# A change to a kernel

A Trainium2 kernel in raw Bass. Each change is traced through the code before it is run; then its result is given, and at the end why.

## The inputs

From the reference program:

~~~python
kernel_name = 'mk_sandwich_d1_jaxref_r4_83e46d'
_drawn_inputs = setup_inputs
def setup_inputs(seed: int=0):
    np.random.seed(seed)
    _w = jnp.asarray
    def _L0_attn_setup():
        import jax, jax.numpy as jnp
        import numpy as np
        D_MODEL = 256
        NUM_HEADS = 16
        HEAD_DIM = D_MODEL // NUM_HEADS
        key = jax.random.key(seed)
        ks = jax.random.split(key, 5)
        B, S = (1, 1024)
        scale = 0.02
        return {'x': jax.random.normal(ks[0], (B, S, D_MODEL), dtype=jnp.float32), 'w_q': jax.random.normal(ks[1], (D_MODEL, D_MODEL), dtype=jnp.float32) * scale, 'w_k': jax.random.normal(ks[2], (D_MODEL, D_MODEL), dtype=jnp.float32) * scale, 'w_v': jax.random.normal(ks[3], (D_MODEL, D_MODEL), dtype=jnp.float32) * scale, 'w_o': jax.random.normal(ks[4], (D_MODEL, D_MODEL), dtype=jnp.float32) * scale}
    _L0_attn_in = _L0_attn_setup()
    def _L0_ffn_setup():
        import jax, jax.numpy as jnp
        import numpy as np
        DIM = 256
        def _reference_tuple_inner(x, W_r, W_k, W_v, mu_r, mu_k):
            B, T, C = x.shape
            x_prev = jnp.concatenate([jnp.zeros((B, 1, C), x.dtype), x[:, :-1, :]], axis=1)
            xr = mu_r * x + (1.0 - mu_r) * x_prev
            xk = mu_k * x + (1.0 - mu_k) * x_prev
            r = jax.nn.sigmoid(jnp.einsum('btc,dc->btd', xr, W_r))
            k = jnp.einsum('btc,dc->btd', xk, W_k)
            k_act = jnp.square(jax.nn.relu(k))
            out = r * jnp.einsum('btc,dc->btd', k_act, W_v)
            new_state = x[:, -1, :]
            return (out, new_state)
        key = jax.random.key(seed)
        ks = jax.random.split(key, 6)
        B, T, C = (8, 512, DIM)
        x = jax.random.normal(ks[0], (B, T, C), dtype=jnp.float32)
        s = 1.0 / np.sqrt(C)
        W_r = jax.random.uniform(ks[1], (C, C), jnp.float32, -s, s)
        W_k = jax.random.uniform(ks[2], (C, C), jnp.float32, -s, s)
        W_v = jax.random.uniform(ks[3], (C, C), jnp.float32, -s, s)
        mu_r = jax.random.uniform(ks[4], (C,), jnp.float32)
        mu_k = jax.random.uniform(ks[5], (C,), jnp.float32)
        return {'x': x, 'W_r': W_r, 'W_k': W_k, 'W_v': W_v, 'mu_r': mu_r, 'mu_k': mu_k}
    _L0_ffn_in = _L0_ffn_setup()
    _d = {'L0_attn_x': _L0_attn_in['x'], 'L0_attn_w_q': _L0_attn_in['w_q'], 'L0_attn_w_k': _L0_attn_in['w_k'], 'L0_attn_w_v': _L0_attn_in['w_v'], 'L0_attn_w_o': _L0_attn_in['w_o'], 'L0_ffn_W_r': _L0_ffn_in['W_r'], 'L0_ffn_W_k': _L0_ffn_in['W_k'], 'L0_ffn_W_v': _L0_ffn_in['W_v'], 'L0_ffn_mu_r': _L0_ffn_in['mu_r'], 'L0_ffn_mu_k': _L0_ffn_in['mu_k']}
    _x0 = _d['L0_attn_x']
    _d['L0_attn_x'] = jax.random.normal(jax.random.fold_in(jax.random.key(seed), 1), (8, 1024, 256), dtype=_x0.dtype)
    del _x0
    return _d
def setup_inputs(seed=0):
    import zlib
    import numpy as np
    out = dict(_drawn_inputs(seed))
    spreads = {}
    factors = {}
    for name, (base, spread) in spreads.items():
        noise = np.random.default_rng([zlib.crc32(name.encode()), seed]).standard_normal(out[name].shape)
        drawn = base * np.exp(spread * noise) if base else spread * noise
        out[name] = jnp.asarray(drawn.astype(out[name].dtype))
    for name, factor in factors.items():
        out[name] = (out[name] * factor).astype(out[name].dtype)
    return out
~~~

## The kernel

This version passes the check below.

~~~python
from contextlib import ExitStack
import concourse.bass as bass
import numpy as np
from concourse import mybir
F32 = mybir.dt.float32
F32R = mybir.dt.float32r
BF16 = mybir.dt.bfloat16
I32 = mybir.dt.int32
ALU = mybir.AluOpType
ACT = mybir.ActivationFunctionType
AX = mybir.AxisListType
B, S, D, H = 8, 1024, 256, 16
EPS = 1e-5
SCALE = 0.25
RANGE = 40.0
STEPS, RATE = 31.0, 0.6
ONES2 = float(np.array([0x3F803F80], np.uint32).view(np.float32)[0])
Q_RUNS = ((0, 0, 3), (3, 0, 2), (5, 0, 1))
K_RUNS = ((0, 0, 2), (2, 0, 2), (4, 0, 1), (5, 2, 1))
W_NAMES = ("wq", "wk", "wv", "wo", "wkf", "wvf", "wr")
class Engine:
    def __init__(self, sem):
        self.sem, self.n, self.queue = sem, 0, []
    def op(self, fn, *waits):
        self.n += 1
        self.queue.append((fn, waits, self.sem, 1))
        return (self.sem, self.n)
    def last(self):
        return (self.sem, self.n)
    def quiet(self, fn, *waits):
        self.queue.append((fn, waits, None, 0))
    def dma(self, fn, counter, *waits):
        counter[1] += 16
        self.queue.append((fn, waits, counter[0], 16))
        return (counter[0], counter[1])
def sandwich_kernel(nc, x, wpack, consts, out):
    with ExitStack() as ctx:
        def sb(name, shape, dt=F32):
            return ctx.enter_context(nc.sbuf_tensor(name, shape, dt))
        def sem(name):
            return ctx.enter_context(nc.semaphore(name))
        WH = sb("WH", [128, 7, 2, 256], F32R)
        WL = sb("WL", [128, 7, 2, 256], F32R)
        ident = sb("ident", [128, 128])
        mask = sb("mask", [128, 128])
        mu = sb("mu", [128, 4])
        ones = sb("ones", [128, 1])
        half = sb("half", [128, 8])
        xA = sb("xA", [128, 8, 256])
        xB = [sb(f"xB{i}", [128, 4, 256]) for i in range(2)]
        xnT = [sb(f"xnT{i}", [128, 2, 1024], F32R) for i in range(2)]
        A = sb("A", [128, 1024])
        Bf = [sb(f"B{i}", [128, 1024], F32R) for i in range(2)]
        C = [sb(f"C{i}", [128, 1024], F32R) for i in range(2)]
        Z = sb("Z", [128, 2, 516])
        CC = sb("CC", [128, 4, 256])
        On = [sb(f"On{i}", [128, 512]) for i in range(2)]
        parts = [[sb(f"p{i}{j}", [128, 512], BF16) for j in range(3)] for i in range(2)]
        parts.append([CC[:, :, :].rearrange("p t c -> p (t c)").bitcast(BF16)[:, j * 512:j * 512 + 512]
                      for j in range(3)])
        parts.append([Z[:, :, :].rearrange("p a b -> p (a b)").bitcast(BF16)[:, j * 512:j * 512 + 512]
                      for j in range(3)])
        scratch = [sb(f"scratch{i}", [128, 512]) for i in range(3)]
        QS = [sb(f"QS{i}", [99, 4, 1024], BF16) for i in range(4)]
        KS = [sb(f"KS{i}", [99, 4, 1024], BF16) for i in range(4)]
        PT = [sb(f"PT{i}", [128, 4, 512]) for i in range(2)]
        V = [sb(f"V{i}", [128, 8, 16, 17]) for i in range(2)]
        st = sb("st", [128, 8, 6])
        mv = sb("mv", [128, 8, 2])
        ve = sb("ve", [128, 8])
        rs1 = sb("rs1", [128, 8])
        sth = sb("sth", [128, 4, 6])
        mvh = sb("mvh", [128, 4, 2])
        veh = sb("veh", [128, 4])
        rsh = sb("rsh", [128, 4])
        rec = sb("rec", [128, 2, 16])
        gsm = sb("gsm", [128, 8])
        carry = sb("carry", [128, 2])
        flag = sb("flag", [1, 1], I32)
        mx = sb("mx", [128, 32])
        PS = [ctx.enter_context(nc.psum_tensor(f"S{i}", [128, 2, 512], F32)) for i in range(2)]
        PO = [ctx.enter_context(nc.psum_tensor(f"O{i}", [128, 512], F32)) for i in range(2)]
        PM = [ctx.enter_context(nc.psum_tensor(f"M{i}", [128, 512], F32)) for i in range(2)]
        pe, act, dve, pool = (Engine(sem(f"s_{n}")) for n in ("pe", "act", "dve", "pool"))
        sp = Engine(None)
        s_const = [sem("s_const"), 0]
        s_w = [[sem(f"s_w{i}"), 0] for i in range(4)]
        s_xa = [[sem(f"s_xa{i}"), 0] for i in range(2)]
        s_xb = [[sem(f"s_xb{i}"), 0] for i in range(2)]
        s_out = [[sem(f"s_out{i}"), 0] for i in range(2)]
        s_qk = [[sem(f"s_qk{i}"), 0] for i in range(4)]
        s_scr = [[sem(f"s_scr{i}"), 0] for i in range(4)]
        scr = nc.dram_tensor("scr", [2, 16, 3, 16, 1024], BF16, kind="Internal").ap()
        stored, scr_read = {}, {}
        g_pe, g_dve, g_sp = sem("g_pe"), sem("g_dve"), sem("g_sp")
        state = {"xA_read": None, "qk_read": None, "ln1": [None, None]}
        x_here = {}
        def load_xa(b):
            for g in range(2):
                x_here[b, g] = sp.dma(lambda e, g=g: e.dma_start(
                    xA[:, 4 * g:4 * g + 4, :], x[b, g * 512:g * 512 + 512, :].rearrange("(t p) c -> p t c", p=128)),
                    s_xa[g], state["xA_read"])
        load_xa(0)
        sp.dma(lambda e: e.dma_start(ident[:, :], consts[:, 0:128]), s_const)
        sp.dma(lambda e: e.dma_start(mask[:, :], consts[:, 128:256]), s_const)
        c_here = sp.dma(lambda e: e.dma_start(mu[:, :], wpack[:, 3584:3588]), s_const)
        stage = {}
        xb_flat = [xB[i][:, :, :].rearrange("p t c -> p (t c)") for i in range(2)]
        for dst, names in ((A, ("wq", "wk")), (xb_flat[0], ("wv", "wo")), (xb_flat[1], ("wkf", "wvf")),
                           (On[0], ("wr",))):
            n = W_NAMES.index(names[0])
            tok = sp.dma(lambda e, dst=dst, n=n, k=len(names): e.dma_start(
                dst[:, 0:512 * k], wpack[:, 512 * n:512 * (n + k)]), s_w[n // 2])
            for k, name in enumerate(names):
                stage[name] = (dst[:, 512 * k:512 * k + 512], tok)
        pool.op(lambda e: e.memset(ones[:, :], 1.0))
        half_set = pool.op(lambda e: e.memset(half[:, :], -0.5))
        rows_set = {}
        def shift_rows(i):
            t = pool.op(lambda e: e.memset(KS[i][96:99, :, :].bitcast(F32), ONES2), pool.last())
            rows_set[i] = pool.op(lambda e: e.memset(QS[i][96:99, :, :].bitcast(F32), 0.0), t)
        for i in range(2):
            v_ones = dve.op(lambda e, i=i: e.memset(V[i][:, :, :, 16:17], 1.0))
        for i in range(2):
            po_set = dve.op(lambda e, i=i: e.memset(PO[i][:, :], 1.0))
        misc_free = [[], []]
        turn = [0]
        def misc():
            k = turn[0] % 2
            turn[0] += 1
            return k, PM[k], misc_free[k]
        scratch_free = [[], [], []]
        lent = [0]
        def borrow():
            k = lent[0] % 3
            lent[0] += 1
            return k, scratch[k], scratch_free[k]
        copier = ["act"]
        def copy(dst, src, *waits):
            if copier[0] == "act":
                return act.op(lambda e: e.activation(dst, src, ACT.Copy), *waits)
            return dve.op(lambda e: e.tensor_copy(dst, src), *waits)
        def products(o, lhs, rhs, c, first):
            for n, (i, j) in enumerate(((0, 0), (0, 1), (1, 0))):
                fn = lambda e, i=i, j=j, n=n: e.matmul(o, lhs(i), rhs(j), start=(c == 0 and n == 0),
                                                       stop=(c == 1 and n == 2))
                if c == 1 and n == 2:
                    return pe.op(fn)
                pe.quiet(fn, *(first if n == 0 else ()))
            return None
        def weight(name, c, cols=slice(0, 256)):
            n = W_NAMES.index(name)
            return lambda i: (WH, WL)[i][:, n, c, cols]
        v_ready = {}
        v_read = {}
        qk_ready = {}
        quad_done = {}
        part_read = [[], [], [], []]
        xnt_ready = {}
        ln1_r = {}
        def ln1_stats(b, g):
            ts = range(4 * g, 4 * g + 4)
            toks = [dve.op(lambda e, t=t: e.bn_stats(st[:, t, :], xA[:, t, :]), x_here[b, g]) for t in ts]
            for t, k in zip(ts, toks):
                d = dve.op(lambda e, t=t: e.bn_aggr(mv[:, t, :], st[:, t, :]), k)
            cols = slice(4 * g, 4 * g + 4)
            p = pool.op(lambda e, cols=cols: e.tensor_scalar(ve[:, cols], mv[:, cols, 1], EPS, None, ALU.add),
                        d)
            ln1_r[g] = pool.op(lambda e, cols=cols: e.tensor_tensor(rs1[:, cols], ve[:, cols], half[:, cols],
                                                                    ALU.pow), p, half_set)
        def ln1_norm(b, g):
            for t in range(4 * g, 4 * g + 4):
                d = dve.op(lambda e, t=t: e.tensor_scalar(xA[:, t, :], xA[:, t, :], mv[:, t, 0:1],
                                                          rs1[:, t:t + 1], ALU.subtract, ALU.mult), ln1_r[g])
            state["ln1"][g] = d
        def p_turn(b, c, g):
            def run():
                k, m, free = misc()
                for t in range(4):
                    fn = lambda e, t=t: e.transpose(m[:, t * 128:t * 128 + 128],
                                                    xA[:, 4 * g + t, c * 128:c * 128 + 128], ident[:, :])
                    if t < 3:
                        pe.quiet(fn, state["ln1"][g], c_here, *free)
                    else:
                        p = pe.op(fn)
                cols = slice(g * 512, g * 512 + 512)
                d = copy(xnT[0][:, c, cols], m[:, :], p, state["qk_read"])
                d = dve.op(lambda e: e.tensor_tensor(xnT[1][:, c, cols], m[:, :], xnT[0][:, c, cols].bitcast(F32),
                                                     ALU.subtract), d)
                misc_free[k] = [d]
                xnt_ready[b, c, g] = d
                state["xA_read"] = p
            return run
        def p_qk(b, i, mt, n):
            def run():
                k, m, free = misc()
                cols = slice(n * 512, n * 512 + 512)
                for c in range(2):
                    if c:
                        yield
                    p = products(m[:, :], weight(("wq", "wk")[i], c, slice(mt * 128, mt * 128 + 128)),
                                 lambda j, c=c: xnT[j][:, c, cols], c,
                                 (xnt_ready[b, 0, n], xnt_ready[b, 1, n], split_of["wk"], *free))
                state["qk_read"] = p
                s, r, s_free = borrow()
                u = i if (b, mt, n) != (0, 0, 1) else 2 + i
                hi, mid, lo = parts[u]
                d = copy(hi[:, :], m[:, :], p, *part_read[u])
                d = dve.op(lambda e: e.tensor_tensor(r[:, :], m[:, :], hi[:, :], ALU.subtract), d, *s_free)
                misc_free[k] = [d]
                d = dve.op(lambda e: e.tensor_copy(mid[:, :], r[:, :]), d)
                q = pool.op(lambda e: e.tensor_tensor(lo[:, :], r[:, :], mid[:, :], ALU.subtract), d,
                            rows_set.get(3))
                scratch_free[s] = [q]
                for j in range(3):
                    tok = sp.dma(lambda e, j=j: e.dma_start(scr[i, 8 * mt:8 * mt + 8, j, :, cols],
                                                            parts[u][j][:, :]), s_scr[u],
                                 d, q, *scr_read.get(mt, []))
                part_read[u] = [tok]
                stored.setdefault((b, mt), {})[u] = tok
            return run
        def p_v(b, g):
            def run():
                k, m, free = misc()
                for t in range(2):
                    if t:
                        yield
                    for c in range(2):
                        rows = slice((2 * g + t) * 128, (2 * g + t) * 128 + 128)
                        p = products(m[:, t * 256:t * 256 + 256], lambda i, c=c, rows=rows: xnT[i][:, c, rows],
                                     weight("wv", c), c, (xnt_ready[b, 0, g // 2], xnt_ready[b, 1, g // 2],
                                                          split_of["wv"], *free))
                d = copy(
                    V[b % 2][:, 2 * g:2 * g + 2, :, 0:16],
                    m[:, :].rearrange("p (t h r) -> p t h r", t=2, h=16), p, v_read.get(b - 2), v_ones)
                misc_free[k] = [d]
                v_ready[b, g] = d
                state["qk_read"] = p
            return run
        def spread(b, qd):
            waits = [*stored[b, qd // 2].values(), quad_done.get((b - 1, qd))]
            for i, (dst, runs) in enumerate(((QS, Q_RUNS), (KS, K_RUNS))):
                for slot, j, n in runs:
                    tok = sp.dma(lambda e, i=i, dst=dst, slot=slot, j=j, n=n: e.dma_start(
                        dst[qd][16 * slot:16 * (slot + n), :, :],
                        scr[i, 4 * qd:4 * qd + 4, j:j + n, :, :].rearrange("h j r n -> (j r) h n")),
                        s_qk[qd], *waits)
            qk_ready[b, qd] = tok
            scr_read[qd // 2] = (scr_read.get(qd // 2, []) + [tok])[-2:]
        C32 = sb("C32", [32, 3, 128], BF16)
        R32 = sb("R32", [32, 2, 128])
        g_d2 = sem("g_d2")
        rows_ready = {}
        gen = [0]
        last_exp = {}
        def maxima(b, qd):
            n = gen[0]
            gen[0] += 1
            exps = list(last_exp.values())
            here = qk_ready[b, qd]
            def on_pe(e):
                for w_ in exps + [here, rows_set[qd]]:
                    e.wait_ge(w_[0], w_[1])
                for u in range(32):
                    j, qt = u // 8, u % 8
                    if u >= 2:
                        e.wait_ge(g_dve, 36 * n + u - 1)
                    for kh in range(2):
                        ins = e.matmul(PS[u % 2][:, kh, :], QS[qd][0:96, j, qt * 128:qt * 128 + 128],
                                       KS[qd][0:96, j, kh * 512:kh * 512 + 512], start=True, stop=True)
                    ins.then_inc(g_pe, 1)
                e.wait_ge(g_dve, 36 * n + 32)
                e.transpose(PS[0][0:32, 0, 0:128], mx[:, 0:32], ident[:, :]).then_inc(g_pe, 1)
                e.wait_ge(g_dve, 36 * n + 36)
                e.wait_ge(g_sp, 48 * (n + 1))
            rows = C32
            tmp = R32
            def on_dve(e):
                for u in range(32):
                    e.wait_ge(g_pe, 33 * n + u + 1)
                    if u == 0 and n:
                        e.wait_ge(g_pe, 33 * n)
                    e.tensor_reduce(mx[:, u:u + 1], PS[u % 2][:, :, :], AX.XY, ALU.max).then_inc(g_dve, 1)
                e.wait_ge(g_pe, 33 * n + 33)
                if n:
                    e.wait_ge(g_sp, 48 * n)
                e.tensor_scalar(tmp[:, 0, :], PS[0][0:32, 0, 0:128], -1.0, None, ALU.mult).then_inc(g_dve, 1)
                e.wait_ge(g_dve, 36 * n + 33)
                e.tensor_copy(rows[:, 0, :], tmp[:, 0, :]).then_inc(g_dve, 1)
                e.wait_ge(g_dve, 36 * n + 34)
                e.tensor_tensor(tmp[:, 1, :], tmp[:, 0, :], rows[:, 0, :], ALU.subtract)\
                    .then_inc(g_dve, 1)
                e.wait_ge(g_dve, 36 * n + 35)
                e.tensor_copy(rows[:, 1, :], tmp[:, 1, :]).then_inc(g_dve, 1)
                e.wait_ge(g_dve, 36 * n + 36)
                e.tensor_tensor(rows[:, 2, :], tmp[:, 1, :], rows[:, 1, :], ALU.subtract)\
                    .then_inc(g_d2, 1)
            def on_sp(e):
                e.wait_ge(g_d2, n + 1)
                e.wait_ge(rows_set[qd][0], rows_set[qd][1])
                for t in range(3):
                    e.dma_start(QS[qd][96 + t:97 + t, :, :].rearrange("a j (q n) -> a (j q) n", n=128),
                                rows[:, t, :]).then_inc(g_sp, 16)
            pe.queue.append((on_pe, "if", None, 0))
            dve.queue.append((on_dve, "if", None, 0))
            sp.queue.append((on_sp, "if", None, 0))
        exp_of, pv_of, s_of = {}, {}, {}
        steps = [(b, qd, hf, kt) for b in range(B) for hf in range(2) for qd in range(4) for kt in range(8)]
        acc_free = [po_set, po_set]
        on_ready, on_read = {}, {}
        def scores(i):
            b, qd, hf, kt = steps[i]
            if kt == 0 and (b, qd) not in rows_ready:
                rows_ready[b, qd] = True
                maxima(b, qd)
            for p in range(2):
                waits = [qk_ready[b, qd], rows_set[qd]]
                if (i - 1, p) in exp_of:
                    waits.append(exp_of[i - 1, p])
                for a in range(2):
                    j = 2 * p + a
                    fn = lambda e, p=p, a=a, j=j: e.matmul(
                        PS[p][:, a, :], KS[qd][0:99, j, kt * 128:kt * 128 + 128],
                        QS[qd][0:99, j, hf * 512:hf * 512 + 512], start=True, stop=True)
                    if a == 0:
                        pe.quiet(fn, *waits)
                    else:
                        s_of[i, p] = pe.op(fn)
                e_fn = lambda e, p=p: e.activation(PT[i % 2][:, 2 * p:2 * p + 2, :], PS[p][:, :, :], ACT.Exp,
                                                   scale=SCALE)
                exp_of[i, p] = act.op(e_fn, s_of[i, p], pv_of.get(i - 2))
                last_exp[p] = exp_of[i, p]
        def values(i):
            b, qd, hf, kt = steps[i]
            g = i // 8
            waits = [exp_of[i, 0], exp_of[i, 1], v_ready[b, kt // 2]]
            if kt == 0:
                waits.append(acc_free[g % 2])
            for j in range(4):
                fn = lambda e, j=j: e.matmul(PO[g % 2][32 * j:32 * j + 17, :], V[b % 2][:, kt, 4 * qd + j, :],
                                             PT[i % 2][:, j, :], start=(kt == 0), stop=(kt == 7))
                if j < 3:
                    pe.quiet(fn, *waits)
                    waits = []
                else:
                    pv_of[i] = pe.op(fn)
            v_read[b] = pv_of[i]
            quad_done[b, qd] = pv_of[i]
            if kt == 7:
                d = dve.op(lambda e: e.tensor_copy(On[g % 2][:, :], PO[g % 2][:, :]), pv_of[i], on_read.get(g - 2))
                acc_free[g % 2] = d
                on_ready[g] = d
        xb_ready = {}
        out_done = [None, None]
        tk = {}
        def load_xb(u):
            b, hf = u // 2, u % 2
            xb_ready[u] = sp.dma(lambda e: e.dma_start(
                xB[hf][:, :, :], x[b, hf * 512:hf * 512 + 512, :].rearrange("(t p) c -> p t c", p=128)),
                s_xb[hf], out_done[hf], split_of["wr"])
        def o_turn(u, qd):
            def run():
                g = 4 * u + qd
                k, m, free = misc()
                for t in range(4):
                    fn = lambda e, t=t: e.transpose(m[:, t * 128:t * 128 + 128],
                                                    On[g % 2][:, t * 128:t * 128 + 128], ident[:, :])
                    if t < 3:
                        pe.quiet(fn, on_ready[g], *free)
                    else:
                        p = pe.op(fn)
                on_read[g] = p
                s = g % 2
                d = dve.op(lambda e: e.reciprocal(rec[:, s, :],
                                                  m[:, :].rearrange("p (h r) -> p h r", r=32)[:, :, 16]), p)
                heads = m[:, :].rearrange("p (t j r) -> p t j r", t=4, j=4)[:, :, :, 0:16]
                over = rec[:, s, :].rearrange("p (t j) -> p t j", t=4).unsqueeze(3).to_broadcast([128, 4, 4, 16])
                dst = CC[:, :, 64 * qd:64 * qd + 64].rearrange("p t (j r) -> p t j r", j=4)
                d = dve.op(lambda e: e.tensor_tensor(dst, heads, over, ALU.mult), d,
                           tk.get("CC_read"), *part_read[2])
                misc_free[k] = [d]
                tk["cc"] = d
            return run
        def turn_half(src, c, ready):
            k, m, free = misc()
            for t in range(4):
                fn = lambda e, t=t: e.transpose(m[:, t * 128:t * 128 + 128],
                                                src[:, t, c * 128:c * 128 + 128], ident[:, :])
                if t < 3:
                    pe.quiet(fn, ready, *free)
                else:
                    p = pe.op(fn)
            return k, m, p
        At = A[:, :].rearrange("p (t c) -> p t c", t=4)
        def o_ct(u, c):
            def run():
                k, m, p = turn_half(CC, c, tk["cc"])
                tk["CC_read"] = p
                cols = slice(c * 512, c * 512 + 512)
                d = copy(Bf[0][:, cols], m[:, :], p, tk.get("B_read"))
                d = dve.op(lambda e: e.tensor_tensor(Bf[1][:, cols], m[:, :], Bf[0][:, cols].bitcast(F32),
                                                     ALU.subtract), d)
                misc_free[k] = [d]
                tk["cT"] = d
            return run
        def token_major(lhs, name, g, ready):
            k, m, free = misc()
            for t in range(2):
                if t:
                    yield
                for c in range(2):
                    cols = slice(c * 512 + (2 * g + t) * 128, c * 512 + (2 * g + t) * 128 + 128)
                    p = products(m[:, t * 256:t * 256 + 256], lambda i, cols=cols: lhs[i][:, cols],
                                 weight(name, c), c, (ready, split_of["wr"], *free))
            return k, m, p
        def norm_stats(g, src, *ready):
            toks = [dve.op(lambda e, t=t: e.bn_stats(sth[:, 2 * g + t, :], src(t)), *ready) for t in range(2)]
            for t in range(2):
                d = dve.op(lambda e, t=t: e.bn_aggr(mvh[:, 2 * g + t, :], sth[:, 2 * g + t, :]), toks[t])
            ts = slice(2 * g, 2 * g + 2)
            p = pool.op(lambda e: e.tensor_scalar(veh[:, ts], mvh[:, ts, 1], EPS, None, ALU.add), d)
            r = pool.op(lambda e: e.tensor_tensor(rsh[:, ts], veh[:, ts], half[:, 0:2], ALU.pow), p)
            return r, d
        def normed(n, dst, src, *waits):
            return dve.op(lambda e: e.tensor_scalar(dst, src, mvh[:, n, 0:1], rsh[:, n:n + 1],
                                                    ALU.subtract, ALU.mult), *waits)
        def o_y(u, g):
            def run():
                hf = u % 2
                k, m, p = yield from token_major(Bf, "wo", g, tk["cT"])
                tk["B_read"] = p
                r, d0 = norm_stats(g, lambda t: m[:, t * 256:t * 256 + 256], p)
                yield REST
                for t in range(2):
                    d = normed(2 * g + t, At[:, 2 * g + t, :], m[:, t * 256:t * 256 + 256], r, d0,
                               tk.get("A_free"))
                misc_free[k] = [d]
                ts = slice(2 * g, 2 * g + 2)
                tk["x1", g] = pool.op(lambda e: e.tensor_tensor(xB[hf][:, ts, :], xB[hf][:, ts, :], At[:, ts, :],
                                                                ALU.add), d, xb_ready[u])
            return run
        def o_x(u, g):
            def run():
                hf = u % 2
                r, d0 = norm_stats(g, lambda t: xB[hf][:, 2 * g + t, :], tk["x1", g])
                yield REST
                for t in range(2):
                    n = 2 * g + t
                    d = normed(n, At[:, n, :], xB[hf][:, n, :], r, d0)
                tk["xn2"] = d
            return run
        def o_z(u, c):
            def run():
                k, m, p = turn_half(At, c, tk["xn2"])
                tk["A_read"] = p
                d = copy(Z[:, c, 1:513], m[:, :], p, tk.get("Z_read"), *(part_read[3] if u == 0 else ()))
                misc_free[k] = [d]
                if u % 2 == 0:
                    d0 = dve.op(lambda e: e.memset(Z[:, c, 0:1], 0.0), tk.get("Z_read"))
                else:
                    d0 = dve.op(lambda e: e.tensor_copy(Z[:, c, 0:1], carry[:, c:c + 1]), tk["carry", c])
                tk["carry", c] = dve.op(lambda e: e.tensor_copy(carry[:, c:c + 1], Z[:, c, 512:513]), d, d0)
                tk["z", c] = [d, d0]
            return run
        def o_xr(u, c):
            def run():
                z, zp = Z[:, c, 1:513], Z[:, c, 0:512]
                cols = slice(c * 512, c * 512 + 512)
                k1, diff, f1 = borrow()
                d = dve.op(lambda e: e.tensor_tensor(diff[:, :], z, zp, ALU.subtract), *tk["z", c], *f1)
                k = dve.op(lambda e: e.scalar_tensor_tensor(
                    out=A[:, cols], in0=diff[:, :], scalar=mu[:, c:c + 1], in1=zp,
                    op0=ALU.mult, op1=ALU.add), d, tk["A_read"], c_here)
                d = copy(Bf[0][:, cols], A[:, cols], k, tk["B_read"])
                tk["xr"] = pool.op(lambda e: e.tensor_tensor(Bf[1][:, cols], A[:, cols],
                                                             Bf[0][:, cols].bitcast(F32), ALU.subtract), d)
                tk["xr_made"] = k
                tk["diff", c] = (k1, diff)
            return run
        def o_xk(u, c):
            def run():
                k1, diff = tk["diff", c]
                cols = slice(c * 512, c * 512 + 512)
                k = dve.op(lambda e: e.scalar_tensor_tensor(
                    out=diff[:, :], in0=diff[:, :], scalar=mu[:, 2 + c:3 + c], in1=Z[:, c, 0:512],
                    op0=ALU.mult, op1=ALU.add), tk["xr_made"])
                tk["mixed"] = k
                d = copy(C[0][:, cols], diff[:, :], k, tk.get("C_read"))
                d = dve.op(lambda e: e.tensor_tensor(C[1][:, cols], diff[:, :], C[0][:, cols].bitcast(F32),
                                                     ALU.subtract), d)
                scratch_free[k1] = [d]
                tk["xk"] = d
            return run
        def o_k(u, mt):
            def run():
                k, m, free = misc()
                for c in range(2):
                    if c:
                        yield
                    p = products(m[:, :], weight("wkf", c, slice(mt * 128, mt * 128 + 128)),
                                 lambda j, c=c: C[j][:, c * 512:c * 512 + 512], c,
                                 (tk["xk"], split_of["wkf"], *free))
                tk["C_read"] = p
                cols = slice(mt * 512, mt * 512 + 512)
                k1, r, f1 = borrow()
                d = dve.op(lambda e: e.tensor_scalar(r[:, :], m[:, :], 0.0, None, ALU.max), p, *f1)
                misc_free[k] = [d]
                q = pool.op(lambda e: e.tensor_tensor(r[:, :], r[:, :], r[:, :], ALU.mult), d)
                tk["sq", mt] = (k1, r, q)
            return run
        def o_act(u, mt):
            def run():
                k1, r, q = tk["sq", mt]
                cols = slice(mt * 512, mt * 512 + 512)
                d = copy(Bf[0][:, cols], r[:, :], q, tk["B_read"])
                d = dve.op(lambda e: e.tensor_tensor(Bf[1][:, cols], r[:, :], Bf[0][:, cols].bitcast(F32),
                                                     ALU.subtract), d)
                scratch_free[k1] = [d]
                tk["kact"] = d
            return run
        def sig_of(u, g):
            if u == 2 * B - 1:
                return PT[0][:, g, :]
            return Z[:, :, :].rearrange("p a b -> p (a b)")[:, g * 512:g * 512 + 512]
        def o_r(u, g):
            def run():
                k, m, p = yield from token_major(Bf, "wr", g, tk["xr"])
                tk["B_read"] = p
                z_free = (tk["mixed"], tk["carry", 0], tk["carry", 1]) if u < 2 * B - 1 else (pv_of[len(steps) - 1],)
                a = act.op(lambda e: e.activation(sig_of(u, g), m[:, :], ACT.Exp, scale=-1.0), p, *z_free)
                misc_free[k] = [a]
                tk["eg", g] = a
            return run
        def o_sig(u, g):
            def run():
                sg = sig_of(u, g)
                d = dve.op(lambda e: e.tensor_scalar(sg, sg, 1.0, None, ALU.add), tk["eg", g])
                tk["sig", g] = dve.op(lambda e: e.reciprocal(sg, sg), d)
            return run
        def o_v(u, g):
            def run():
                k, m, p = yield from token_major(Bf, "wvf", g, tk["kact"])
                tk["B_read"] = p
                cols = slice(g * 512, g * 512 + 512)
                d = dve.op(lambda e: e.tensor_tensor(A[:, cols], m[:, :], sig_of(u, g), ALU.mult), p,
                           tk["sig", g], tk["xr"])
                misc_free[k] = [d]
                tk["Z_read"] = d
                tk["f", g] = d
            return run
        def o_out(u, g):
            def run():
                b, hf = u // 2, u % 2
                r, d0 = norm_stats(g, lambda t: At[:, 2 * g + t, :], tk["f", g])
                yield REST
                for t in range(2):
                    n = 2 * g + t
                    d = normed(n, At[:, n, :], At[:, n, :], r, d0)
                ts = slice(2 * g, 2 * g + 2)
                q = pool.op(lambda e: e.tensor_tensor(xB[hf][:, ts, :], xB[hf][:, ts, :], At[:, ts, :], ALU.add),
                            d)
                tk["A_free"] = q
                if g == 1:
                    out_done[hf] = sp.dma(lambda e: e.dma_start(
                        out[b, hf * 512:hf * 512 + 512, :].rearrange("(t p) c -> p t c", p=128),
                        xB[hf][:, :, :]), s_out[hf], q)
            return run
        REST = -1.0
        EVEN = """P0 P1 P2 Oot3 P3 Oct0 Oct1 Oy0 Oy1 P4 Ox0 Ox1 P5 Oz0 Oz1 Oxr0 Oxr1 Oxk0 Oxk1 P6 P7 Or0 Or1 Osig0 Ok0 Osig1 Ok1 Oact0 Oact1 Ov0 Ov1 Oout0 Oout1"""
        ODD = """P0 P1 P2 Oot3 P3 Oct0 Oct1 Oy0 Oy1 P4 Ox0 Ox1 P5 Oz0 Oz1 Oxr0 Oxr1 Oxk0 Oxk1 P6 P7 Or0 Or1 Osig0 Ok0 Osig1 Ok1 Oact0 Oact1 Ov0 Ov1 Oout0 Oout1"""
        FIRST = """B0 B1 B2 B3 P0 P1 P2 P3 P4 P5 P6 P7"""
        NEW = (11, 19, 27)
        LN1_AT = (4, 6, 15, 17)
        SPREAD_AT = (10, 18, 26)
        COST = {"t": .43, "q": .65, "k": .65, "v": .65, "ot": .43, "ct": .43, "y": .65, "z": .43, "r": .65}
        AHEAD = (("t00", "t10", "t01", "t11", "q00", "k00", "q01", "k01"),
                 ("q10", "k10", "q11", "k11", "v0", "v1", "v2", "v3"))
        LAST = """Oot3 Oct0 Oct1 Oy0 Oy1 Ox0 Ox1 Oz0 Oz1 Oxr0 Oxr1 Or0 Oxk0 Oxk1 Ok0 Ok1 Osig0 Or1 Oact0 Oact1 Osig1 Ov0 Ov1 Oout0 Oout1"""
        def ahead(b, name):
            kind, at = name[0], tuple(int(d) for d in name[1:])
            if kind == "t":
                return p_turn(b, *at)
            if kind == "v":
                return p_v(b, *at)
            return p_qk(b, "qk".index(kind), *at)
        def part(u, word):
            kinds = {"ot": o_turn, "ct": o_ct, "y": o_y, "x": o_x, "z": o_z, "xr": o_xr, "xk": o_xk, "k": o_k,
                     "act": o_act, "r": o_r, "sig": o_sig, "v": o_v, "out": o_out}
            if word[0] in "PB":
                b = u // 2 + 1 if word[0] == "P" else 0
                name = AHEAD[u % 2 if word[0] == "P" else 1][int(word[1:])]
                return (ahead(b, name), COST[name[0]], 1 if name[0] == "t" else 2) if b < B else None
            if word == ".":
                return rest, 0, 1
            at = u - 1
            kind = word[1:-1]
            pieces = 2 if kind in ("y", "k", "r", "v") else 1
            return (kinds[kind](at, int(word[-1])), COST.get(kind, 0), pieces) if at >= 0 else None
        def rest():
            yield REST
        def whole(fn):
            for _ in fn() or ():
                pass
        def in_pieces(todo):
            for fn, cost, pieces in todo:
                yield cost
                for rest in fn() or ():
                    yield REST if rest else cost
        def split_weights(names):
            for name in names:
                n = W_NAMES.index(name)
                src, here = stage[name]
                hi = WH[:, n, :, :].rearrange("p a b -> p (a b)")
                lo = WL[:, n, :, :].rearrange("p a b -> p (a b)")
                d = copy(hi, src, here)
                split_of[name] = dve.op(lambda e, lo=lo, src=src, hi=hi: e.tensor_tensor(lo, src, hi.bitcast(F32),
                                                                                      ALU.subtract), d)
        split_of = {}
        for g in range(2):
            ln1_stats(0, g)
        for g in range(2):
            ln1_norm(0, g)
        split_weights(["wq", "wk"])
        for c in range(2):
            p_turn(0, c, 0)()
        for i in range(2):
            whole(p_qk(0, i, 0, 0))
        for c in range(2):
            p_turn(0, c, 1)()
        load_xa(1)
        for i in range(2):
            whole(p_qk(0, i, 0, 1))
        spread(0, 0)
        spread(0, 1)
        for i in range(4):
            shift_rows(i)
        split_weights(["wv"])
        for g in range(4):
            whole(p_v(0, g))
        k0, m0, f0 = misc()
        k1, m1, f1 = misc()
        for n, m in ((0, m0), (1, m1)):
            for t in range(2):
                for k in range(2):
                    wt = stage[("wq", "wk")[n]][0][:, k * 256 + t * 128:k * 256 + t * 128 + 128]
                    fn = lambda e, m=m, t=t, k=k, wt=wt: e.matmul(m[:, t * 128:t * 128 + 128], wt, wt,
                                                                  start=(k == 0), stop=(k == 1))
                    last = pe.op(fn, stage["wq"][1], *f0, *f1)
        ks, temp, fs = borrow()
        gram = temp[:, 0:256]
        for t in range(2):
            d = dve.op(lambda e, t=t: e.tensor_tensor(gram[:, t * 128:t * 128 + 128],
                                                      m0[:, t * 128:t * 128 + 128], mask[:, :], ALU.mult),
                       last, c_here, *fs)
        d = dve.op(lambda e: e.tensor_tensor(temp[:, 256:512], m1[:, 0:256], gram, ALU.mult), d)
        d = dve.op(lambda e: e.tensor_reduce(gsm[:, 0:2], temp[:, 256:512].rearrange("p (t n) -> p t n", t=2),
                                             AX.X, ALU.add), d)
        last = pe.op(lambda e: e.matmul(m0[:, 0:2], mask[:, :], gsm[:, 0:2], start=True, stop=True), d)
        lim = (RANGE / (SCALE * D)) ** 2
        d = dve.op(lambda e: e.tensor_scalar(gsm[:, 2:4], m0[:, 0:2], lim, None, ALU.is_lt), last)
        last = pe.op(lambda e: e.matmul(m1[0:1, 0:2], ones[:, :], gsm[:, 2:4], start=True, stop=True),
                     d, half_set)
        d = dve.op(lambda e: e.tensor_reduce(gsm[0:1, 4:5], m1[0:1, 0:2], AX.X, ALU.add), last)
        flagged = dve.op(lambda e: e.tensor_scalar(flag[0:1, 0:1], gsm[0:1, 4:5], 255.5, None, ALU.is_lt), d)
        misc_free[0], misc_free[1], scratch_free[ks] = [flagged], [flagged], [flagged]
        split_weights(["wo", "wkf", "wvf", "wr"])
        copier[0] = "dve"
        scores(0)
        for u in range(2 * B):
            b, hf = u // 2, u % 2
            todo = [w for w in (part(u, word) for word in (FIRST if u == 0 else (EVEN, ODD)[hf]).split()) if w is not None]
            rate = max((sum(c * n for _, c, n in todo) + 3 * COST["ot"]) / STEPS, RATE)
            pieces = in_pieces(todo)
            cost, spent = next(pieces, None), 0.0
            for s in range(32):
                i = 32 * u + s
                if i + 1 < len(steps):
                    scores(i + 1)
                values(i)
                if s == 0 and u > 0:
                    load_xb(u - 1)
                if s in NEW:
                    o_turn(u, NEW.index(s))()
                    spent += COST["ot"]
                if cost == REST:
                    cost = next(pieces, None)
                while cost is not None and (cost <= 0 or spent + cost / 2 <= rate * (s + 1) or s == 31):
                    if cost == REST and s < 31:
                        break
                    spent += max(cost, 0.0)
                    cost = next(pieces, None)
                if (u, s) == (0, 12):
                    spread(0, 2)
                    spread(0, 3)
                if u == 0 and s in (2, 3, 4, 5):
                    (ln1_stats, ln1_norm)[s % 2](1, s // 2 - 1)
                if b + 2 < B and (hf, s) == (0, 20):
                    load_xa(b + 2)
                if hf == 1 and s in LN1_AT and b + 2 < B:
                    k = LN1_AT.index(s)
                    (ln1_stats, ln1_norm)[k % 2](b + 2, k // 2)
                if b + 1 < B and hf == 1 and s in SPREAD_AT:
                    spread(b + 1, SPREAD_AT.index(s))
            if b + 1 < B and hf == 1:
                spread(b + 1, 3)
        load_xb(2 * B - 1)
        copier[0] = "act"
        for word in LAST.split():
            whole(part(2 * B, word)[0])
        block = ctx.enter_context(nc.Block())
        def play(e, eng):
            reg = None
            waited = {}
            for fn, waits, sm, by in eng.queue:
                if isinstance(waits, str):
                    if reg is None:
                        e.wait_ge(flagged[0], flagged[1])
                        reg = e.value_load(flag[0:1, 0:1], min_val=0, max_val=1)
                    with e.If(reg):
                        fn(e)
                    continue
                need = {}
                for wt in waits:
                    if wt is not None:
                        key = wt[0].name
                        if need.get(key, (None, 0))[1] < wt[1]:
                            need[key] = wt
                for key, wt in need.items():
                    if waited.get(key, 0) < wt[1]:
                        waited[key] = wt[1]
                        e.wait_ge(wt[0], wt[1])
                ins = fn(e)
                if sm is not None:
                    ins.then_inc(sm, by)
        @block.sync
        def _(e):
            play(e, sp)
            for c in s_scr:
                e.wait_ge(c[0], c[1])
            for hf in range(2):
                e.wait_ge(s_out[hf][0], s_out[hf][1])
        @block.gpsimd
        def _(e):
            play(e, pool)
        @block.scalar
        def _(e):
            play(e, act)
        @block.vector
        def _(e):
            play(e, dve)
        @block.tensor
        def _(e):
            play(e, pe)
def kernel(**inputs):
    import numpy as _np
    import concourse.bacc as _bacc
    from concourse import mybir as _mybir
    from concourse.bass_utils import run_bass_kernel_spmd as _run
    def rows(a):
        return _np.ascontiguousarray(_np.asarray(a).T.reshape(2, 128, 256).transpose(1, 0, 2)).reshape(128, 512)
    names = ["L0_attn_w_q", "L0_attn_w_k", "L0_attn_w_v", "L0_attn_w_o", "L0_ffn_W_k", "L0_ffn_W_v",
             "L0_ffn_W_r"]
    mus = [_np.asarray(inputs[n]).reshape(2, 128).T for n in ("L0_ffn_mu_r", "L0_ffn_mu_k")]
    wpack = _np.ascontiguousarray(_np.concatenate([rows(inputs[n]) for n in names] + mus, axis=1))
    p = _np.arange(128)
    consts = _np.concatenate([(p[:, None] == p[None, :]), (p[:, None] // 16 == p[None, :] // 16)],
                             axis=1).astype(_np.float32)
    arrays = {"x_dram": _np.ascontiguousarray(inputs["L0_attn_x"]), "w_dram": wpack, "c_dram": consts}
    nc = _bacc.Bacc("TRN2", target_bir_lowering=False, num_devices=1)
    args = [nc.dram_tensor(n, a.shape, _mybir.dt.from_np(a.dtype), kind="ExternalInput").ap()
            for n, a in arrays.items()]
    args.append(nc.dram_tensor("out_dram", (B, S, D), _mybir.dt.float32, kind="ExternalOutput").ap())
    sandwich_kernel(nc, *args)
    r = _run(nc, [arrays], core_ids=[0])
    return _np.asarray(r.results[0]["out_dram"])
~~~

## The check

Each version is built for the chip and then run in the instruction-level simulator with its race detector on. The run must end, and the outputs must be finite and agree with the reference within bounds. A version can fail by a data race, a semaphore race, a deadlock, NaN or inf, wrong values, a read of memory that it has not written, or a refusal by the build. The simulator fills memory that was never written with NaN and refuses most reads of bytes that still belong to an earlier tile. The race detector takes semaphore waits and drains, with what follows from them, as order. Queue order serves between TensorE's matmuls and transposes, except in the row-tile case below; on another engine it does not order a compute instruction's write after an earlier compute instruction's read, whatever the distance. It also counts as data races, when nothing orders them, two engines on one PSUM bank and 32-partition quadrant, reads included; two matmuls from different row tiles of one tiling mode into one bank and quadrant; and two Pool instructions in which different Q7 cores both read or both write the same 16 partitions, the cores being counted from each operand's start partition. A wait on an engine's compute instruction covers its earlier compute instructions. Most reads of SBUF or PSUM bytes last written under another tensor's name are refused, padding included.

## Change 1, to the kernel above

~~~diff
--- before.py
+++ after.py
@@ -89,6 +89,7 @@
         s_xb = [[sem(f"s_xb{i}"), 0] for i in range(2)]
         s_out = [[sem(f"s_out{i}"), 0] for i in range(2)]
         s_qk = [[sem(f"s_qk{i}"), 0] for i in range(4)]
+        s_first = [sem("s_first"), 0]
         s_scr = [[sem(f"s_scr{i}"), 0] for i in range(4)]
         scr = nc.dram_tensor("scr", [2, 16, 3, 16, 1024], BF16, kind="Internal").ap()
         stored, scr_read = {}, {}
@@ -153,7 +154,7 @@
             return lambda i: (WH, WL)[i][:, n, c, cols]
         v_ready = {}
         v_read = {}
-        qk_ready = {}
+        qk_ready, first_ready = {}, {}
         quad_done = {}
         part_read = [[], [], [], []]
         xnt_ready = {}
@@ -165,7 +166,7 @@
                 d = dve.op(lambda e, t=t: e.bn_aggr(mv[:, t, :], st[:, t, :]), k)
             cols = slice(4 * g, 4 * g + 4)
             p = pool.op(lambda e, cols=cols: e.tensor_scalar(ve[:, cols], mv[:, cols, 1], EPS, None, ALU.add),
-                        d)
+                        d, rows_set.get(3))
             ln1_r[g] = pool.op(lambda e, cols=cols: e.tensor_tensor(rs1[:, cols], ve[:, cols], half[:, cols],
                                                                     ALU.pow), p, half_set)
         def ln1_norm(b, g):
@@ -210,7 +211,7 @@
                 misc_free[k] = [d]
                 d = dve.op(lambda e: e.tensor_copy(mid[:, :], r[:, :]), d)
                 q = pool.op(lambda e: e.tensor_tensor(lo[:, :], r[:, :], mid[:, :], ALU.subtract), d,
-                            rows_set.get(3))
+                            rows_set[max(rows_set)])
                 scratch_free[s] = [q]
                 for j in range(3):
                     tok = sp.dma(lambda e, j=j: e.dma_start(scr[i, 8 * mt:8 * mt + 8, j, :, cols],
@@ -237,16 +238,19 @@
                 v_ready[b, g] = d
                 state["qk_read"] = p
             return run
-        def spread(b, qd):
+        def spread(b, qd, cols=slice(0, 1024)):
             waits = [*stored[b, qd // 2].values(), quad_done.get((b - 1, qd))]
             for i, (dst, runs) in enumerate(((QS, Q_RUNS), (KS, K_RUNS))):
                 for slot, j, n in runs:
                     tok = sp.dma(lambda e, i=i, dst=dst, slot=slot, j=j, n=n: e.dma_start(
-                        dst[qd][16 * slot:16 * (slot + n), :, :],
-                        scr[i, 4 * qd:4 * qd + 4, j:j + n, :, :].rearrange("h j r n -> (j r) h n")),
-                        s_qk[qd], *waits)
-            qk_ready[b, qd] = tok
-            scr_read[qd // 2] = (scr_read.get(qd // 2, []) + [tok])[-2:]
+                        dst[qd][16 * slot:16 * (slot + n), :, cols],
+                        scr[i, 4 * qd:4 * qd + 4, j:j + n, :, cols].rearrange("h j r n -> (j r) h n")),
+                        s_qk[qd] if cols.stop == 1024 else s_first, *waits)
+            if cols.start == 0:
+                first_ready[b, qd] = tok
+            if cols.stop == 1024:
+                qk_ready[b, qd] = tok
+                scr_read[qd // 2] = (scr_read.get(qd // 2, []) + [tok])[-2:]
         C32 = sb("C32", [32, 3, 128], BF16)
         R32 = sb("R32", [32, 2, 128])
         g_d2 = sem("g_d2")
@@ -314,7 +318,7 @@
                 rows_ready[b, qd] = True
                 maxima(b, qd)
             for p in range(2):
-                waits = [qk_ready[b, qd], rows_set[qd]]
+                waits = [(first_ready if hf == 0 and kt < 4 else qk_ready)[b, qd], rows_set[qd]]
                 if (i - 1, p) in exp_of:
                     waits.append(exp_of[i - 1, p])
                 for a in range(2):
@@ -568,7 +572,7 @@
         REST = -1.0
         EVEN = """P0 P1 P2 Oot3 P3 Oct0 Oct1 Oy0 Oy1 P4 Ox0 Ox1 P5 Oz0 Oz1 Oxr0 Oxr1 Oxk0 Oxk1 P6 P7 Or0 Or1 Osig0 Ok0 Osig1 Ok1 Oact0 Oact1 Ov0 Ov1 Oout0 Oout1"""
         ODD = """P0 P1 P2 Oot3 P3 Oct0 Oct1 Oy0 Oy1 P4 Ox0 Ox1 P5 Oz0 Oz1 Oxr0 Oxr1 Oxk0 Oxk1 P6 P7 Or0 Or1 Osig0 Ok0 Osig1 Ok1 Oact0 Oact1 Ov0 Ov1 Oout0 Oout1"""
-        FIRST = """B0 B1 B2 B3 P0 P1 P2 P3 P4 P5 P6 P7"""
+        FIRST = """B6 B7 B0 B1 B2 B3 P0 P1 P2 P3 P4 P5 P6 P7"""
         NEW = (11, 19, 27)
         LN1_AT = (4, 6, 15, 17)
         SPREAD_AT = (10, 18, 26)
@@ -621,22 +625,22 @@
         for g in range(2):
             ln1_norm(0, g)
         split_weights(["wq", "wk"])
+        for i in range(2):
+            shift_rows(i)
         for c in range(2):
             p_turn(0, c, 0)()
         for i in range(2):
             whole(p_qk(0, i, 0, 0))
+        spread(0, 0, slice(0, 512))
         for c in range(2):
             p_turn(0, c, 1)()
-        load_xa(1)
         for i in range(2):
             whole(p_qk(0, i, 0, 1))
-        spread(0, 0)
+        spread(0, 0, slice(512, 1024))
+        load_xa(1)
         spread(0, 1)
-        for i in range(4):
+        for i in range(2, 4):
             shift_rows(i)
-        split_weights(["wv"])
-        for g in range(4):
-            whole(p_v(0, g))
         k0, m0, f0 = misc()
         k1, m1, f1 = misc()
         for n, m in ((0, m0), (1, m1)):
@@ -663,7 +667,9 @@
         d = dve.op(lambda e: e.tensor_reduce(gsm[0:1, 4:5], m1[0:1, 0:2], AX.X, ALU.add), last)
         flagged = dve.op(lambda e: e.tensor_scalar(flag[0:1, 0:1], gsm[0:1, 4:5], 255.5, None, ALU.is_lt), d)
         misc_free[0], misc_free[1], scratch_free[ks] = [flagged], [flagged], [flagged]
-        split_weights(["wo", "wkf", "wvf", "wr"])
+        split_weights(["wv"])
+        for g in range(2):
+            whole(p_v(0, g))
         copier[0] = "dve"
         scores(0)
         for u in range(2 * B):
@@ -689,6 +695,8 @@
                         break
                     spent += max(cost, 0.0)
                     cost = next(pieces, None)
+                if u == 0 and 4 <= s < 8:
+                    split_weights([W_NAMES[s - 1]])
                 if (u, s) == (0, 12):
                     spread(0, 2)
                     spread(0, 3)
~~~

### Trace

1. The diff, hunk by hunk.
 - A semaphore `s_first` and a dict `first_ready` are added.
 - The Pool op on `ve` gains the wait `rows_set.get(3)`. The `lo` op waits `rows_set[max(rows_set)]`.
 - `spread` takes `cols`. Loads that stop short of 1024 count on `s_first`, and only full-stop loads set `qk_ready` and `scr_read`.
 - `scores` waits `first_ready` when `hf == 0 and kt < 4`.
 - `FIRST` gains `B6 B7` at its head.
 - `shift_rows(0..1)` moves earlier. `spread(0, 0)` is split in two, and `load_xa(1)` moves.
 - The prologue keeps only `p_v(0, 0..1)`. `wv` is split after the flag code.
 - `wo`, `wkf`, `wvf`, `wr` are split inside the loop at u=0, s=4..7.

2. Pool order. Do the 96-partition memsets meet start-0 ops on other Q7 cores? `shift_rows(0)` waits `pool.last()`, and the later `lo` ops wait `rows_set[1]`. `shift_rows(2)` again waits `pool.last()`. The next Pool ops, in `ln1_stats(1, …)` or `p_qk`, wait `rows_set[3]`. The Trainium skill says consecutive Pool instructions are no barrier between cores, and these waits supply one. Closed.

3. Half loads of quad 0. The first spread issues 3+4=7 DMAs on `s_first`, so its token is 112, the full count. It reads scr columns 0:512, and `stored[0,0]` then holds `parts[0]` and `parts[1]`, the two n=0 stores. The second spread waits all four tokens and takes `s_qk[0]` to 112. For i=0..3, `scores` reads KS columns `kt*128`, at most 511, and QS 0:512, which matches. From kt=4 it also waits `qk_ready`. For the other quads the default slice sets both dicts.

4. Reuse of scr columns 0:512 at b=1. `scr_read[0]` lacks the `s_first` token. The store waits `d`, which follows a PE product issued after `scores(0)`, and that waited `s_first`. Closed transitively. `maxima(0,0)` waits `qk_ready` and not `s_first`. Its matmuls sit under `If(reg)`, taken only when the weight Gram limit is exceeded. With weights at scale 0.02, row and column norms are about 0.32, so the per-head products are near 2.6 (squared head norms of roughly 1.6 each), against lim = (40/64)^2 = 0.39 on a sum of squared inner products. The Gram product sums 16·16 terms: diagonal about 16·0.1² = 0.16, off-diagonal about 240·0.1²/256 ≈ 0.01, so near 0.17, under 0.39. The branch is probably not taken.

5. V tiles 2 and 3. Are `v_ready[0,2]` and `v_ready[0,3]` set before `values(4)` and `values(6)`? The todo cost is 2.6+5.2+1.72+5.2 = 14.72, so (14.72+1.29)/31 = 0.52 and the rate is 0.6. Pieces cost 0.65.
 - s=0: 0.325 ≤ 0.6, spent 0.65.
 - s=1: 0.975 ≤ 1.2, spent 1.3, B6 done.
 - s=2: spent 1.95.
 - s=3: 2.275 ≤ 2.4, spent 2.6, B7 done.
 Both keys exist in time.

6. The same budget further on: is B3 (`k11`) done when `spread(0, 2)` is issued at s=12? B6, B7, B0..B3 are 12 pieces.
 - s=4: 3.25. s=5: 3.9. s=6: 4.225 > 4.2, none. s=7: 4.55. s=8: 5.2. s=9: 5.85. s=10: 6.5, ten pieces.
 - s=11: `o_turn` adds 0.43, spent 6.93, and 7.255 > 7.2, none.
 - s=12: 7.255 ≤ 7.8, spent 7.58, eleven pieces. 7.905 > 7.8 stops it.
 The twelfth piece, holding `k11`'s store, has not run. `stored[0,1]` has key 1 from `k10` only. `spread(0, 2)` and `spread(0, 3)` then read `scr[1, 8:16, :, :, 512:1024]` before anything wrote it. That store later waits `scr_read[1]`, so it is ordered after the reads, and KS[2] and KS[3] get unwritten DRAM. This is a definite fault.

7. Late weight splits. `W_NAMES[s - 1]` gives s=4 `wo`, s=5 `wkf`, s=6 `wvf`, s=7 `wr`. The `xB` staging is safe, because `load_xb` waits `split_of["wr"]` and is first called at u=1. `A` is first rewritten by the o-chain at u=1, while the Gram code reads it in the prologue.

8. `wr` is staged in `On[0]` by the DMA on `s_w[3]`. Who else writes `On[0]` by s=7? Within one trip, `values(i)` runs before `split_weights`. At i=7, kt=7 and g=0, so `tensor_copy(On[g % 2][:, :], PO[g % 2][:, :])` writes `On[0]`. Its waits are `pv_of[7]` and `on_read.get(-2)`, which is None.

9. Does anything order that copy after the DMA? `s_w[3]` is waited only by `copy(hi, src, here)` for `wr`, which is queued on DVE after this copy. No earlier wait in any queue names `s_w[3]`. The other loads on SP have their own semaphores, and the Trainium skill says DMAs through one engine are not ordered and only the completion semaphore shows that data landed. So no wait on `s_w[3]` stands between the DMA write of `On[0][:, 0:512]` and the DVE write of the same bytes. The removed prologue split had supplied that wait.

10. The split itself then reads `On[0]` just after the DVE write, waiting only `s_w[3]`. The skill says a DVE read-after-write on the same engine needs a semaphore, so this pair is unordered. Even when ordered, WH and WL for `wr` would hold attention sums instead of weights.

11. Ranking. The `On[0]` conflict comes at step 7 on every schedule, since it lies in missing waits and not in timing. The unwritten scr read comes after step 12's issue point and would show as a refused read or NaN. Wrong `wr` values would show only later. The forecast is a data race on `On[0]`, with the unwritten DRAM read as the next candidate.

Verdict before the run: it fails with a data race (chance of passing: 2 in 100).

### Result

The version failed with a data race.

~~~text
RaceCondition: Single-core race (core 0)
READ(On0) without proper synchronization with prior op WRITE(On0) which is DVE instruction #86, but this READ is only synchronized with DVE instructions through #84.
Prior Instruction I-4450 : DVE TensorCopy wait:S[s_pe]>=53 out=[dt.float32@On0_set:[[512, 128], [1, 512]]] in=[dt.float32@O0_set:[[512, 128], [1, 512]]]  update:S[s_dve]++1
Current Instruction I-4452 : DVE TensorCopy wait:S[s_w3]>=16 out=[dt.float32r@WH_set+3072:[[3584, 128], [1, 512]]] in=[dt.float32@On0_set:[[512, 128], [1, 512]]]  update:S[s_dve]++1
~~~

## Trying a fix

Steps 8 to 10 found it: I-4450, DVE #86, writes On0 at i=7; I-4452, the `wr` split, reads it with waits through #84. The split must come first and the copy wait for it. Step 6's early `spread` and step 4's missing `s_first` wait are mended too.

~~~diff
--- before.py
+++ after.py
@@ -264,5 +264,5 @@
             here = qk_ready[b, qd]
             def on_pe(e):
-                for w_ in exps + [here, rows_set[qd]]:
+                for w_ in exps + [first_ready[b, qd], here, rows_set[qd]]:
                     e.wait_ge(w_[0], w_[1])
                 for u in range(32):
@@ -352,5 +352,6 @@
             quad_done[b, qd] = pv_of[i]
             if kt == 7:
-                d = dve.op(lambda e: e.tensor_copy(On[g % 2][:, :], PO[g % 2][:, :]), pv_of[i], on_read.get(g - 2))
+                d = dve.op(lambda e: e.tensor_copy(On[g % 2][:, :], PO[g % 2][:, :]), pv_of[i],
+                           on_read.get(g - 2, split_of["wr"]))
                 acc_free[g % 2] = d
                 on_ready[g] = d
@@ -696,7 +697,7 @@
                     spent += max(cost, 0.0)
                     cost = next(pieces, None)
-                if u == 0 and 4 <= s < 8:
-                    split_weights([W_NAMES[s - 1]])
-                if (u, s) == (0, 12):
+                if u == 0 and 3 <= s < 7:
+                    split_weights([W_NAMES[s]])
+                if (u, s) == (0, 13):
                     spread(0, 2)
                     spread(0, 3)
~~~

The `wr` split now ends at s=6, and the On copy at i=7 waits for its token, so weights are read before the overwrite. At s=13, 7.905 is within 8.4, so the twelfth piece stores `k11` before both spreads, and `scores(16)` is queued only at s=15. The remaining risk is a fault hidden so far, such as the split loads of QS0 and KS0 beside early scores. A pass is likely. Chance of passing: 80 in 100.

The patched version passed the check.

The pass confirms that the patched version holds in the simulator, not on a chip. The patch cures the fault by splitting `wr` before its staging is overwritten. The copy at g=1 also lists that token, though `On[1]` stages nothing. `spread(0, 2)` and `spread(0, 3)` lose one step of lead. No run tested the three hunks apart, and the `s_first` wait stands in a branch that step 4 calls probably not taken. Moving both spreads to s=14 would also serve.

## Why change 1 failed

The deciding rule is the checker's: on DVE, a read after a write by the same engine needs a wait or an explicit drain. The VectorE page of the Trainium skill warns of the same read-after-write. Before the change all splits were queued ahead of `scores(0)`, so `On[0]` was read before any copy of sums.

A chip would be harmed. Whenever the copy has landed, `wr` becomes attention sums, so even a correct wait would leave wrong weights.

The trace in hindsight. The forecast was right. Steps 7, 8 and 10 decided it. Step 9's pair, the DMA write against the copy, is not reported; the wait for `split_of["wr"]` also covers it in the patched version.

Step 4 is false in "off-diagonal about 240·0.1²/256 ≈ 0.01": the products of independent q and k Gram entries average 0, leaving about 16·0.1024² = 0.168, still under 0.39. Its "sum of squared inner products" holds: the code sums products of a q Gram entry and a k Gram entry, and over one head that sum equals the sum of squared entries of the head's q-k weight product.

Step 6 recounts correctly: eleven pieces by s=12. No run showed that second fault by itself. In the patched version the twelfth piece is spent at s=13, in the same trip and before both spreads are issued.

To carry over. When a split of staged weights moves from a prologue into a loop, find the first loop write to each staging buffer, and check that the last staged read is both issued before it and ordered before it, by its own wait or by a wait that it follows.
